# A change to a kernel

A Trainium2 kernel in Tile. Each change is traced through the code before it is run; then its result is given, and at the end why.

## The reference

~~~python
import numpy as np
import jax
import jax.numpy as jnp
def _softmax(x, axis=-1):
    return jax.nn.softmax(x, axis=axis)
def _gelu(x):
    return jax.nn.gelu(x, approximate=True)
def _silu(x):
    return jax.nn.silu(x)
def _sigmoid(x):
    return jax.nn.sigmoid(x)
def _layernorm(x, axis=-1, eps=1e-05):
    m = jnp.mean(x, axis=axis, keepdims=True)
    v = jnp.var(x, axis=axis, keepdims=True)
    return (x - m) / jnp.sqrt(v + eps)
def _scatter_add(tgt, idx, src, axis=0):
    return tgt.at[idx].add(src)
def _segment_sum(src, seg, n):
    return jax.ops.segment_sum(src, seg, n)
kernel_name = 'mk_cond_seq_d2_seqx_r4_95e627'
def setup_inputs(seed: int=0):
    np.random.seed(seed)
    _w = jnp.asarray
    def _rec_inputs():
        import jax
        import jax.numpy as jnp
        _rk = jax.random.key(seed)
        x = 1.648e-05 + 1 * jax.random.normal(jax.random.fold_in(_rk, 1), (4, 512, 288), jnp.float32)
        _lenS = 512 - jax.random.randint(jax.random.fold_in(_rk, 7), (4,), 0, max(1, 512 // 4) + 1, jnp.int32)
        _lenS2 = 512 - jax.random.randint(jax.random.fold_in(_rk, 8), (4,), 0, max(1, 512 // 4) + 1, jnp.int32)
        cond_1152 = 0.00914911 + 1.00357 * jax.random.normal(jax.random.fold_in(_rk, 11), (4, 288), jnp.float32)
        return (x, cond_1152)
    x, cond_1152 = _rec_inputs()
    def _L0_cond_setup():
        import jax, jax.numpy as jnp
        import numpy as np
        NUM_HEADS = 16
        NUM_EXPERTS = 4
        TOP_K = 2
        LN_EPS = 1e-06
        def _ln(h):
            mu = jnp.mean(h, axis=-1, keepdims=True)
            var = jnp.var(h, axis=-1, keepdims=True)
            return (h - mu) * jax.lax.rsqrt(var + LN_EPS)
        def _modulate(h, shift, scale):
            return h * (1.0 + scale[:, None, :]) + shift[:, None, :]
        key = jax.random.key(seed)
        ks = jax.random.split(key, 12)
        B, N, C = (8, 256, 288)
        H = 4 * C
        E = NUM_EXPERTS
        s = 0.02
        return {'x': jax.random.normal(ks[0], (B, N, C), jnp.float32), 'c': jax.random.normal(ks[1], (B, C), jnp.float32), 'w_adaln': jax.random.normal(ks[2], (C, 6 * C), jnp.float32) * s, 'b_adaln': jnp.zeros((6 * C,), jnp.float32), 'w_qkv': jax.random.normal(ks[3], (C, 3 * C), jnp.float32) * s, 'b_qkv': jnp.zeros((3 * C,), jnp.float32), 'w_proj': jax.random.normal(ks[4], (C, C), jnp.float32) * s, 'b_proj': jnp.zeros((C,), jnp.float32), 'w_gate': jax.random.normal(ks[5], (C, E), jnp.float32) * s, 'w1': jax.random.normal(ks[6], (E, C, H), jnp.float32) * s, 'b1': jnp.zeros((E, H), jnp.float32), 'w2': jax.random.normal(ks[7], (E, H, C), jnp.float32) * s, 'b2': jnp.zeros((E, C), jnp.float32)}
    _L0_cond_all = _L0_cond_setup()
    _L0_cond_in = {k: v for k, v in _L0_cond_all.items() if k in ('w_adaln', 'b_adaln', 'w_qkv', 'b_qkv', 'w_proj', 'b_proj', 'w_gate', 'w1', 'b1', 'w2', 'b2')}
    del _L0_cond_all
    def _L1_cond_setup():
        import jax, jax.numpy as jnp
        import numpy as np
        from jax.scipy.linalg import expm
        N, D, COND_DIM = (288, 64, 288)
        B, T = (16, 256)
        def _rotation(cond, W, b):
            v = jax.nn.silu(cond) @ W.T + b
            iu, ju = jnp.triu_indices(D, k=1)
            A = jnp.zeros((cond.shape[0], D, D), dtype=v.dtype)
            A = A.at[:, iu, ju].set(v).at[:, ju, iu].set(-v)
            return expm(A)
        key = jax.random.key(seed)
        k1, k2, k3, k4, k5 = jax.random.split(key, 5)
        x = jax.random.normal(k1, (B, T, N), dtype=jnp.float32)
        cond = jax.random.normal(k2, (B, COND_DIM), dtype=jnp.float32)
        P = jax.random.normal(k3, (N, D), dtype=jnp.float32)
        n_skew = D * (D - 1) // 2
        bound = 1.0 / np.sqrt(COND_DIM)
        W = jax.random.uniform(k4, (n_skew, COND_DIM), minval=-bound, maxval=bound, dtype=jnp.float32)
        b = jax.random.uniform(k5, (n_skew,), minval=-bound, maxval=bound, dtype=jnp.float32)
        return {'x': x, 'cond': cond, 'P': P, 'W': W, 'b': b}
    _L1_cond_all = _L1_cond_setup()
    _L1_cond_in = {k: v for k, v in _L1_cond_all.items() if k in ('P', 'W', 'b')}
    del _L1_cond_all
    return {'x': x, 'cond_1152': cond_1152, 'L0_cond_w_adaln': _L0_cond_in['w_adaln'], 'L0_cond_b_adaln': _L0_cond_in['b_adaln'], 'L0_cond_w_qkv': _L0_cond_in['w_qkv'], 'L0_cond_b_qkv': _L0_cond_in['b_qkv'], 'L0_cond_w_proj': _L0_cond_in['w_proj'], 'L0_cond_b_proj': _L0_cond_in['b_proj'], 'L0_cond_w_gate': _L0_cond_in['w_gate'], 'L0_cond_w1': _L0_cond_in['w1'], 'L0_cond_b1': _L0_cond_in['b1'], 'L0_cond_w2': _L0_cond_in['w2'], 'L0_cond_b2': _L0_cond_in['b2'], 'L1_cond_P': _L1_cond_in['P'], 'L1_cond_W': _L1_cond_in['W'], 'L1_cond_b': _L1_cond_in['b']}
def reference(x, cond_1152, L0_cond_w_adaln, L0_cond_b_adaln, L0_cond_w_qkv, L0_cond_b_qkv, L0_cond_w_proj, L0_cond_b_proj, L0_cond_w_gate, L0_cond_w1, L0_cond_b1, L0_cond_w2, L0_cond_b2, L1_cond_P, L1_cond_W, L1_cond_b):
    import jax
    import jax.numpy as jnp
    def _L0_cond_ref(x, c, w_adaln, b_adaln, w_qkv, b_qkv, w_proj, b_proj, w_gate, w1, b1, w2, b2):
        import jax, jax.numpy as jnp
        import numpy as np
        NUM_HEADS = 16
        NUM_EXPERTS = 4
        TOP_K = 2
        LN_EPS = 1e-06
        def _ln(h):
            mu = jnp.mean(h, axis=-1, keepdims=True)
            var = jnp.var(h, axis=-1, keepdims=True)
            return (h - mu) * jax.lax.rsqrt(var + LN_EPS)
        def _modulate(h, shift, scale):
            return h * (1.0 + scale[:, None, :]) + shift[:, None, :]
        B, N, C = x.shape
        nh = NUM_HEADS
        hd = C // nh
        mod = jax.nn.silu(c) @ w_adaln + b_adaln
        sh_msa, sc_msa, g_msa, sh_mlp, sc_mlp, g_mlp = jnp.split(mod, 6, axis=-1)
        h = _modulate(_ln(x), sh_msa, sc_msa)
        qkv = (h @ w_qkv + b_qkv).reshape(B, N, 3, nh, hd).transpose(2, 0, 3, 1, 4)
        q, k, v = (qkv[0], qkv[1], qkv[2])
        attn = jax.nn.softmax(jnp.einsum('bhqd,bhkd->bhqk', q, k) * hd ** (-0.5), axis=-1)
        o = jnp.einsum('bhqk,bhkd->bhqd', attn, v).transpose(0, 2, 1, 3).reshape(B, N, C)
        o = o @ w_proj + b_proj
        x = x + g_msa[:, None, :] * o
        xn = _modulate(_ln(x), sh_mlp, sc_mlp)
        xf = xn.reshape(-1, C)
        gate_logits = xf @ w_gate
        topk_logits, topk_idx = jax.lax.top_k(gate_logits, TOP_K)
        gates = jax.nn.softmax(topk_logits, axis=-1)
        cw = jnp.sum(jax.nn.one_hot(topk_idx, NUM_EXPERTS, dtype=xf.dtype) * gates[..., None], axis=1)
        hmid = jax.nn.gelu(jnp.einsum('tc,ech->eth', xf, w1) + b1[:, None, :], approximate=True)
        eo = jnp.einsum('eth,ehc->etc', hmid, w2) + b2[:, None, :]
        moe = jnp.einsum('te,etc->tc', cw, eo).reshape(B, N, C)
        return x + g_mlp[:, None, :] * moe
    def _L1_cond_ref(x, cond, P, W, b):
        import jax, jax.numpy as jnp
        import numpy as np
        from jax.scipy.linalg import expm
        N, D, COND_DIM = (288, 64, 288)
        B, T = (16, 256)
        def _rotation(cond, W, b):
            v = jax.nn.silu(cond) @ W.T + b
            iu, ju = jnp.triu_indices(D, k=1)
            A = jnp.zeros((cond.shape[0], D, D), dtype=v.dtype)
            A = A.at[:, iu, ju].set(v).at[:, ju, iu].set(-v)
            return expm(A)
        U, _ = jnp.linalg.qr(P)
        R = _rotation(cond, W, b)
        z = jnp.einsum('btn,nd->btd', x, U)
        z_rot = jnp.einsum('btd,bde->bte', z, R)
        x_rot = x + jnp.einsum('btd,nd->btn', z_rot - z, U)
        return x_rot
    x = _L0_cond_ref(x, cond_1152, L0_cond_w_adaln, L0_cond_b_adaln, L0_cond_w_qkv, L0_cond_b_qkv, L0_cond_w_proj, L0_cond_b_proj, L0_cond_w_gate, L0_cond_w1, L0_cond_b1, L0_cond_w2, L0_cond_b2)
    x = _L1_cond_ref(x, cond_1152, L1_cond_P, L1_cond_W, L1_cond_b)
    return x
~~~

## The kernel

This version passes the check below. Parts that the changes do not touch are left out, as marked.

~~~python
import math
from contextlib import ExitStack
import concourse.bass as bass
import concourse.tile as tile
from concourse import mybir
from concourse.bass import ds, ts
from concourse.masks import make_identity
from concourse._compat import with_exitstack
F32 = mybir.dt.float32
I32 = mybir.dt.int32
AF = mybir.ActivationFunctionType
ALU = mybir.AluOpType
# ... lines 13 to 22 left out
HALVES = 2
CAPS = (640, 576, 576, 512)
FIRST = (0, 640, 1216, 1792)
SLOTS = 2304
ROW = 288 + 2 * 4
# ... lines 28 to 52 left out
):
# ... lines 54 to 57 left out
    NT = N // P
# ... lines 59 to 61 left out
    E, _, H = w1.shape
    NF = H // P
    D = pT.shape[0]
    NV = br.shape[0]
# ... lines 66 to 170 left out
    with tc.tile_pool(name="skew", bufs=1, side="right") as skew, tc.tile_pool(
        name="ps_sk", bufs=1, space=PSUM
    ) as ps_sk:
        av = skew.tile([B, NV], F32, name="av")
        brs = skew.tile([B, NV], F32, name="brs")
        nc.sync.dma_start(out=brs, in_=br.partition_broadcast(B))
        NQ = 4
        QV = NV // NQ
        for i in range(NQ):
# ... lines 180 to 188 left out
            nc.vector.tensor_add(av[:, ts(i, QV)], pa, brs[:, ts(i, QV)])
# ... lines 190 to 196 left out
        um = skew.tile([D, B, D], F32, name="um")
        for b in range(B):
            nc.sync.dma_start(out=um[:, b, :], in_=up[b : b + 1])
        pt = ps_sk.tile([D, B, D], F32, name="pt")
        for b in range(B):
            nc.tensor.transpose(pt[:, b, :], um[:, b, :], ident[:D, :D])
        nc.vector.tensor_sub(A, um, pt)
# ... lines 204 to 475 left out
    with ExitStack() as s2:
# ... lines 477 to 481 left out
        dram = s2.enter_context(tc.tile_pool(name="dram", bufs=1, space=DRAM))
# ... lines 483 to 753 left out
):
# ... lines 755 to 758 left out
    NT = N // P
# ... lines 760 to 762 left out
    E, _, H = w1.shape
    NF = H // P
    D = pT.shape[0]
    NV = br.shape[0]
# ... lines 767 to 793 left out
    dram = ctx.enter_context(tc.tile_pool(name="dram", bufs=1, space=DRAM))
    slots = [dram.tile([SLOTS, ROW], F32, name=f"slots{h}") for h in range(HALVES)]
# ... lines 796 to 837 left out
    with ExitStack() as s1:
# ... lines 839 to 1003 left out
            nc.scalar.activation(
                dst[:, k, :],
                pt[:CC, :],
                AF.Identity,
                bias=modT[:, 2 * which, k, b : b + 1],
                scale=modT[:, 2 * which + 1, k, b : b + 1],
            )
        def clear_slots():
            def clear(h, i):
                nc.gpsimd.dma_start(out=slots[h][ts(i, P), :], in_=empty)
            return [
                lambda h=h, i=i: clear(h, i)
                for h in range(HALVES)
                for i in range(SLOTS // P)
            ]
        wg = rt.tile([P, E, C], F32, name="wg")
        def gate_vectors():
            rows = ada.tile([E, C], F32, name="wgrows")
            wgd = dram.tile([E, C], F32, name="wgd")
            def turn():
                pw = ps_m.tile([P, N], F32, tag="m", name="pwg")
                for k in range(NK):
                    nc.tensor.transpose(
                        pw[:E, ts(k, CC)], wgT[:, k, :], ident[:CC, :CC]
                    )
                nc.vector.tensor_copy(rows, pw[:E, :C])
            def spread():
                nc.sync.dma_start(out=wgd, in_=rows)
                nc.sync.dma_start(
                    out=wg.rearrange("p e c -> p (e c)"),
                    in_=wgd.rearrange("e c -> (e c)").partition_broadcast(P),
                )
            return [turn, spread]
        def other_modulation():
            rows = ada.tile([P, C], F32, name="modrows")
            mdr = dram.tile([4, B, C], F32, name="mdr")
            to = (gates[:, 0], modrow[:, 0], modrow[:, 1], gates[:, 1])
            def product():
                pr = ps_m.tile([P, N], F32, tag="m", name="pr")
                for k in range(NK):
                    for i in range(4):
                        nc.tensor.matmul(
                            pr[ts(i, HQ), :C],
                            scp[:, k, :],
                            wadb[:, k, ts(i, C)],
                            start=(k == 0),
                            stop=(k == NK - 1),
                        )
                nc.vector.tensor_add(rows, pr[:, :C], badr)
                one = rows[2 * HQ : 3 * HQ, :]
                nc.vector.tensor_scalar_add(one, one, 1.0)
            def spread():
                for i in range(4):
                    nc.sync.dma_start(out=mdr[i], in_=rows[i * HQ : i * HQ + B, :])
                    nc.sync.dma_start(out=to[i], in_=mdr[i].partition_broadcast(P))
            return [product, spread]
        def skew_matrices():
            width = NV // 4
            right.close()
            skew = right.enter_context(tc.tile_pool(name="skew", bufs=1, side="right"))
            um = skew.tile([D, B, D], F32, name="um")
            udr = dram.tile([D, B, D], F32, name="udr")
            wr = skew.tile([CC, NK, NV], F32, name="wr")
# ... lines 1067 to 1080 stand in the diff
                    )
            def product():
                pa = ps_m.tile([P, N], F32, tag="m", name="pa")
                for k in range(NK):
                    for i in range(4):
                        nc.tensor.matmul(
                            pa[ts(i, HQ), :width],
                            scp[:, k, :],
                            wr[:, k, ts(i, width)],
                            start=(k == 0),
                            stop=(k == NK - 1),
                        )
                nc.vector.tensor_add(row, pa[:, :width], brs)
            def stores(i, half):
                at, count = 0, 0
                for r in range(D - 1):
                    n = D - 1 - r
                    lo, hi = max(at, i * width), min(at + n, (i + 1) * width)
                    count += lo < hi
                    if lo < hi and count % 2 == half:
                        nc.sync.dma_start(
                            out=udr[r, :, ds(r + 1 + lo - at, hi - lo)],
                            in_=row[i * HQ : i * HQ + B, ds(lo - i * width, hi - lo)],
                        )
                    at += n
            def load():
                nc.sync.dma_start(out=um, in_=udr)
            def last():
                pt = ps_m.tile([P, N], F32, tag="m", name="ptA")
                for b in range(B):
                    nc.tensor.transpose(
                        pt[:D, ts(b, D)], um[:, b, :], ident[:D, :D]
                    )
                nc.vector.tensor_sub(
                    A.rearrange("p b d -> p (b d)"),
                    um.rearrange("p b d -> p (b d)"),
                    pt[:D, : B * D],
                )
                right.close()
            idle = [lambda: None]
            return (
                [loads]
                + idle * 2
                + [product]
                + [lambda i=i: stores(i // 2, i % 2) for i in range(8)]
                + [load]
                + idle * 2
                + [last]
            )
        def rotations():
            right.close()
            ep = right.enter_context(tc.tile_pool(name="ep", bufs=1, side="right"))
            fs = ep.tile([D, B], F32, name="fs")
            need = ep.tile([D, SQUARINGS_FAST, B], F32, name="need")
            shrink = ep.tile([D, B], F32, name="shrink")
            I4 = ep.tile([D, B, D], F32, name="I4")
            pw = ep.tile([D, 4, B, D], F32, name="pw")
            An = ep.tile([D, B, D], F32, name="An")
            X, Y = XY[:, 0], XY[:, 1]
            DEG = 4
            def flat(m):
                return m.rearrange("p b d -> p (b d)")
# ... lines 1143 to 1465 left out
        def normalize(n):
            b, g = divmod(n, NG)
            if g == 0:
                oTs[b] = rt.tile([P, NG, N], F32, tag="oT", name=f"oT{b}")
            oraw = rt.tile([P, N], F32, tag="oraw", name=f"oraw{n}", bufs=2)
            den = rt.tile([P, 2, N // HQ], F32, tag="den", name=f"den{n}", bufs=2)
            rr = rrows[n % 2]
            def first():
                nc.scalar.copy(oraw, avs[n])
                for h in range(4):
                    r = h * HQ + HD
                    nc.sync.dma_start(
                        out=den[ts(h, HQ), 0, :],
                        in_=oraw[r : r + 1, :].rearrange("o (p c) -> o p c", c=N // HQ),
                    )
            def reciprocals():
                nc.vector.reciprocal(den[:, 1, :], den[:, 0, :])
                nc.vector.tensor_reduce(stat[:, :, n : n + 1], den, AX.X, ALU.add)
                for h in range(4):
                    r = h * HQ + HD
                    nc.sync.dma_start(
                        out=rr[r : r + 1, :].rearrange("o (p c) -> o p c", c=N // HQ),
                        in_=den[ts(h, HQ), 1, :],
                    )
            def divide():
                rd = rt.tile([P, N], F32, tag="rd", name=f"rd{n}")
                nc.vector.stream_shuffle(rd, rr, [HD] * HQ)
                nc.vector.tensor_mul(oTs[b][:, g, :], oraw, rd)
            return first, reciprocals, divide
        def residual(b):
            gb = small.tile([P, C], F32, tag="gb", name=f"gb{b}", bufs=2)
            nc.gpsimd.tensor_tensor(gb, gates[:, 0, b, :], bp, ALU.mult)
            for t in range(NT):
                xt = xs[:, b * NT + t, :]
                nc.gpsimd.tensor_tensor(xt, xt, gb, ALU.add)
        def merge(b):
            def tile_of(t):
                po = ps_m.tile([P, C], F32, tag="m", name=f"po{b}{t}")
                for g in range(NG):
                    nc.tensor.matmul(
                        po,
                        oTs[b][:, g, ts(t, P)],
                        wp[:, g, :],
                        start=(g == 0),
                        stop=(g == NG - 1),
                    )
                xt = xs[:, b * NT + t, :]
                og = small.tile([P, C], F32, tag="og", name=f"og{b}{t}", bufs=2)
                nc.vector.tensor_mul(og, po, gates[:, 0, b, :])
                nc.vector.tensor_add(xt, xt, og)
            return [lambda t=t: tile_of(t) for t in range(NT)]
        def route(b):
            xr = rt.tile([P, NT, ROW], F32, tag="xr", name=f"xr{b}", bufs=B // HALVES)
            parts = statistics(b, 1)
            def norm():
                xh = normalized(b, 1, *parts)
                for t in range(NT):
                    nc.vector.tensor_mul(xh[:, t, :], xh[:, t, :], modrow[:, 1, b, :])
                    nc.vector.tensor_add(
                        xr[:, t, :C], xh[:, t, :], modrow[:, 0, b, :]
                    )
            return [norm] + choose(b, xr)
# ... lines 1528 to 1533 stand in the diff
            if b1 == 0:
                halves[h] = (
                    small.tile([P, 2, TH, E], F32, tag="kk", name=f"kk{h}", bufs=2),
                    small.tile([P, TH, 2, E], F32, tag="raw", name=f"raw{h}", bufs=2),
                    small.tile([P, TH, E], F32, tag="both", name=f"both{h}", bufs=2),
                    small.tile([P, TH + 1, E], F32, tag="sums", name=f"sums{h}", bufs=2),
                    [],
                )
            kk, raw, both, sums, xrs = halves[h]
            xrs.append(xr)
            k1, k2 = kk[:, 0, tiles, :], kk[:, 1, tiles, :]
            kept = []
            lg = small.tile([P, NT, E], F32, tag="lg", name=f"lg{b}")
            def logits(t):
                for e in range(E):
                    pr = small.tile([P, C], F32, tag="og", name=f"pl{b}{t}{e}", bufs=2)
                    nc.vector.scalar_tensor_tensor(
                        pr,
                        xr[:, t, :C],
                        1.0,
                        wg[:, e, :],
                        ALU.mult,
                        ALU.mult,
                        accum_out=lg[:, t, e : e + 1],
                    )
            def weights_of():
                def top(i, eq):
                    m = small.tile([P, NT], F32, tag=f"m{i}", name=f"m{i}{b}")
                    nc.vector.tensor_reduce(m, lg, AX.X, ALU.max)
                    nc.vector.tensor_tensor(
                        eq, lg, m.unsqueeze(2).to_broadcast([P, NT, E]), ALU.is_equal
                    )
                    nc.vector.tensor_mul(eq, eq, rank)
                    first = small.tile([P, NT], F32, tag=f"f{i}", name=f"f{i}{b}")
                    nc.vector.tensor_reduce(first, eq, AX.X, ALU.max)
                    nc.vector.tensor_tensor(
                        eq, eq, first.unsqueeze(2).to_broadcast([P, NT, E]), ALU.is_equal
                    )
                    return m
                m1 = top(1, k1)
                nc.vector.scalar_tensor_tensor(lg, k1, -3.0e38, lg, ALU.mult, ALU.add)
                m2 = top(2, k2)
                g2 = small.tile([P, NT], F32, tag="g2", name=f"g2{b}")
                nc.vector.tensor_sub(g2, m2, m1)
                nc.scalar.activation(g2, g2, AF.Exp)
                kept.append(g2)
            def gates_of():
                g2 = kept[0]
                g1 = small.tile([P, NT], F32, tag="g1", name=f"g1{b}")
                nc.vector.tensor_scalar_add(g1, g2, 1.0)
                nc.vector.reciprocal(g1, g1)
                nc.vector.tensor_mul(g2, g2, g1)
                nc.vector.tensor_add(both[:, tiles, :], k1, k2)
                if b1 == 0:
                    nc.vector.memset(sums[:, 0, :], 0.0)
                for t in range(b1 * NT, (b1 + 1) * NT):
                    nc.vector.tensor_add(sums[:, t + 1, :], sums[:, t, :], both[:, t, :])
                nc.vector.tensor_tensor(
                    raw[:, tiles, 1, :],
                    k2,
                    token2[:, tiles].unsqueeze(2).to_broadcast([P, NT, E]),
                    ALU.add,
# ... lines 1596 to 1605 left out
            def ranks_of():
                pc = ps_m.tile([P, N], F32, tag="m", name=f"pc{h}")
                pn = pc[:, TH * E : (TH + 1) * E]
                nc.tensor.matmul(
                    pc[:, : TH * E],
# ... lines 1611 to 1615 left out
                nc.tensor.matmul(
                    pc[:, : TH * E],
                    every,
                    sums[:, :TH, :].rearrange("p t e -> p (t e)"),
# ... lines 1620 to 1622 left out
                nc.tensor.matmul(pn, every, sums[:, TH, :], start=True, stop=True)
                def square(name):
                    return small.tile([P, E, E], F32, tag=name, name=f"{name}{h}", bufs=1)
                pos = small.tile([P, TH + 1, E], F32, tag="pos", name=f"pos{h}", bufs=1)
                nc.vector.tensor_copy(
                    pos.rearrange("p t e -> p (t e)"), pc[:, : (TH + 1) * E]
                )
                size = small.tile([P, E], F32, tag="size", name=f"size{h}", bufs=1)
                nc.vector.scalar_tensor_tensor(
                    size, pos[:, TH, :], float(E), tie, ALU.mult, ALU.add
# ... lines 1633 to 1651 left out
                        number[part, E : E + 1], number[part, half + 1 : half + 2]
                    )
                nc.vector.tensor_copy(brow[h], number)
                ends_ = small.tile([P, 2, E, E], F32, tag="ends", name=f"ends{h}", bufs=1)
                nc.vector.tensor_tensor(
                    ends_,
                    bounds,
                    has.rearrange("p r e -> p e r").unsqueeze(1).to_broadcast([P, 2, E, E]),
                    ALU.mult,
                )
                first_last = small.tile([P, 2, E], F32, tag="fl", name=f"fl{h}", bufs=1)
                nc.vector.tensor_reduce(first_last, ends_, AX.X, ALU.add)
                nc.vector.tensor_copy(lastslot[:, h], first_last[:, 1])
                nc.vector.tensor_add(nextslot[:, h], first_last[:, 0], pos[:, TH, :])
                kept.extend((pos, has, first_last[:, 0]))
            def by_rank():
                has = kept[2]
                of = small.tile([P, TH * 2, E, E], F32, tag="of", name=f"of{h}", bufs=1)
                nc.vector.tensor_tensor(
                    of,
                    raw.rearrange("p t k e -> p (t k) e")
                    .unsqueeze(2)
                    .to_broadcast([P, TH * 2, E, E]),
                    has.unsqueeze(1).to_broadcast([P, TH * 2, E, E]),
                    ALU.mult,
                )
                for i, xr_ in enumerate(xrs):
                    nc.vector.tensor_reduce(
                        xr_[:, :, C:],
                        of[:, ds(i * NT * 2, NT * 2)].rearrange(
                            "p (t k) r e -> p t (k r) e", k=2
                        ),
                        AX.X,
                        ALU.add,
                    )
                bias = small.tile([P, E, NF, E], F32, tag="bias", name=f"bias{h}", bufs=1)
                nc.vector.tensor_tensor(
                    bias,
                    b1s.rearrange("p e f -> p f e")
                    .unsqueeze(1)
                    .to_broadcast([P, E, NF, E]),
                    has.unsqueeze(2).to_broadcast([P, E, NF, E]),
                    ALU.mult,
                )
                nc.vector.tensor_reduce(b1r[:, h], bias, AX.X, ALU.add)
            def slots_of():
                pos, _, firsts = kept[1:]
                pos = pos[:, :TH, :]
                def all_(m):
                    return m.unsqueeze(1).to_broadcast([P, TH, E])
                nc.vector.tensor_tensor(pos, pos, all_(firsts), ALU.add)
                over = small.tile([P, 2, TH, E], F32, tag="over", name=f"over{h}", bufs=1)
                nc.vector.tensor_tensor(
                    over[:, 0], pos, all_(lastslot[:, h]), ALU.is_ge
                )
                nc.vector.scalar_tensor_tensor(
                    pos, over[:, 0], 1.0e6, pos, ALU.mult, ALU.add
                )
                nc.vector.tensor_tensor(
                    over, kk, pos.unsqueeze(1).to_broadcast([P, 2, TH, E]), ALU.mult
                )
                idx = small.tile([P, 2, TH], F32, tag="idx", name=f"idx{h}", bufs=1)
# ... lines 1714 to 1731 stand in the diff
                weights_of,
                gates_of,
            ] + ([ranks_of, by_rank, slots_of] if b1 == BH - 1 else [])
        NN = B * NG
        norm, turns, values = begin(0)
        shift_scale()
        norm()
        for piece in turns + project(0) + values:
            piece()
        ST = CAPS[0] // P
        NB = 2
        XROW = ROW - C + 3 * P
        TILES = (5, 5, 4, 4)
# ... lines 1745 to 1750 stand in the diff
            nc.sync.dma_start(out=xg[:, :n, : 2 * P], in_=rows[:, :, : 2 * P])
            for g in range(4):
                nc.sync.dma_start(
                    out=xg[:, :n, ds(2 * P + g * HQ, HQ)], in_=rows[:, :, 2 * P : C]
                )
            nc.sync.dma_start(out=xg[:, :n, 3 * P :], in_=rows[:, :, C:])
            return xg
        def take_slots(i, xg):
            h, r = divmod(i, E)
            n = TILES[r]
            weight = small.tile([P, ST], F32, tag="weight", name=f"weight{i}")
            place = small.tile([P, ST], I32, tag="place", name=f"place{i}")
            xgT = wx.tile([P, NK, CAPS[0]], F32, tag="xgT", name=f"xgT{i}")
            taken[i] = (weight, place, xgT)
            if r == 1:
                shared[h] = (
                    wx.tile([P, NK, 64], F32, tag="xgS", name=f"xgS{h}"),
                    wx.tile([P, NF, 64], F32, tag="hmS", name=f"hmS{h}"),
                )
            def ends():
                for to, at in ((weight, 3 * P), (place, 3 * P + E)):
                    if r == 1:
                        nc.scalar.copy(to[:, : n - 1], xg[:, : n - 1, at + r])
                        for half in range(2):
                            part = ts(half, P // 2)
                            nc.scalar.copy(
                                to[part, n - 1 : n], xg[part, n - 1, at + r + half : at + r + half + 1]
                            )
                    else:
                        nc.scalar.copy(to[:, :n], xg[:, :n, at + r])
                if r == 2:
                    nc.scalar.copy(xgT[:, :, :64], shared[h][0])
            def transpose(t):
                pt = ps_m.tile([P, NK, P], F32, tag="m", name=f"pt{i}{t}")
                for k in range(NK):
                    nc.tensor.transpose(pt[:, k, :], xg[:, t, ts(k, P)], ident)
                nc.scalar.copy(xgT[:, :, ds(t * P + (64 if r == 2 else 0), P)], pt)
                if r == 1 and t == n - 1:
                    nc.scalar.copy(shared[h][0], pt[:, :, 64:])
            return [ends] + [lambda t=t: transpose(t) for t in range(n)]
        shared = {}
        taken, wxs = {}, []
        def skew():
            beside[:0] = skew_matrices() + [exponentials]
        def exponentials():
            pieces = []
            for piece in rotations():
                pieces += [piece, lambda: None]
            beside[:0] = pieces
        def prefetch():
            wxs.append(
                ctx.enter_context(tc.tile_pool(name="wx", bufs=1, side="right"))
            )
        clears = clear_slots()
        def clear():
            for _ in range(HALVES * SLOTS // P // 4):
                clears.pop(0)()
        vectors = gate_vectors()
        beside = [lambda: None] + other_modulation() + vectors + [clear] * 4
        beside += [skew, prefetch]
        chain, basis = triangular()
        held, divides = [], {}
        def gather_oldest():
            n, t, es = held.pop(0)
# ... lines 1815 to 1818 left out
        def divide(n):
            if n in divides:
                divides[n].pop(0)()
        def column():
            chain.pop(0)()
        def also(step, *pieces):
            steps[step].extend(pieces)
        def routing(b):
            def start():
                norm, logits0, logits1, top, gates_, *end = route(b)
                also((1, 2), norm)
                also((1, 3), logits0)
                also((2, 0), logits1)
                also((2, 1), top)
                also((2, 2), gates_)
                if end:
                    also((3, 0), end[0])
                    also((3, 1), *end[1:])
            return start
        def beginning(b):
            def start():
                norm, turns, values = begin(b)
                also((2, 1), norm)
                also((2, 3), *turns[:2])
                also((3, 0), turns[2], values[0])
                also((3, 2), values[1])
                also((3, 3), *values[2:])
            return start
        for n in range(NN):
            b, g = divmod(n, NG)
            if g == 0:
                steps = {(i, t): [] for i in range(NG) for t in range(NT)}
                if b > 0:
                    merges = merge(b - 1)
                    also((0, 3), *merges[:2])
                    also((1, 1), *merges[2:], routing(b - 1))
                else:
                    for step in ((0, 3), (1, 1), (1, 2), (1, 3), (2, 0), (2, 2), (3, 1)):
                        also(step, column)
                if b + 1 < B:
                    also((1, 3), beginning(b + 1))
                also((0, 0), column)
                also((0, 1), column)
                also((1, 0), column)
                also((3, 2), column)
                also((3, 3), column)
                also((2, 3), lambda b=b: residual(b))
                for i in range(NG):
                    for t in (1, 2):
                        also((i, t), lambda n=n + i - 1: divide(n))
            if n + 1 < NN:
                query, key = project(n + 1)
                steps[g, int(g == 3)].insert(0, query)
                steps[g, 2].append(key)
            if n == NN - 1:
                wx = wxs[0]
                weights = [expert_weights(0)]
                xg0 = load_slots(0, a2, "hT", 1)
                takes = take_slots(0, xg0)
                also((3, 2), *takes[:3])
                also((3, 3), *takes[3:])
            for t in range(NT):
                held.append((n, t, weigh(n, t)))
                if len(held) > 1:
                    gather_oldest()
                for piece in steps[g, t]:
# ... lines 1885 to 1890 stand in the diff
            piece()
        last_merge = [
            lambda: divide(NN - 1),
            None,
            lambda: divide(NN - 1),
            None,
            *merge(B - 1),
        ]
    with ExitStack() as s2:
        ps_x = s2.enter_context(tc.tile_pool(name="ps_x", bufs=1, space=PSUM))
        turn_ = [0]
        def bank_pair(name):
            turn_[0] += 1
            if turn_[0] % 3:
                return ps_s.tile([P, 2, N], F32, tag="z", name=name)
            return ps_x.tile([P, 2, N], F32, tag="x", name=name)
        hp = s2.enter_context(tc.tile_pool(name="hp", bufs=2))
        fin = s2.enter_context(tc.tile_pool(name="fin", bufs=1))
        weights2 = [expert_weights2(0)]
        def second_bias(i, at):
            b2s = hp.tile([P, C], F32, tag="b2s", name=f"b2s{i}{at}", bufs=2)
            nc.gpsimd.indirect_dma_start(
                out=b2s,
                out_offset=None,
                in_=b2,
                in_offset=bass.IndirectOffsetOnAxis(
                    ap=brow[i // E][:, at : at + 1], axis=0
                ),
                bounds_check=E - 1,
                oob_is_err=False,
            )
            return b2s
        def subspace():
            for k in range(NK):
                pa = ps_m.tile([P, N], F32, tag="m", name=f"pu{k}")
                nc.tensor.matmul(
                    pa[:CC, : B * D],
                    uT[:D, ts(k, CC)],
                    XY[:, 0].rearrange("p b d -> p (b d)"),
                    start=True,
                    stop=True,
                )
                nc.vector.tensor_copy(
                    UR[:, k].rearrange("p b d -> p (b d)"), pa[:CC, : B * D]
                )
        def hidden(i):
            h, r = divmod(i, E)
            xgT = taken[i][2]
            w1s, w1r = weights[i]
            SB = CAPS[r] // NB
            hm = hp.tile([P, NF, CAPS[0]], F32, tag="hm", name=f"hm{i}", bufs=1)
            for f0 in range(0, NF, 2):
                phs = []
                for f in range(f0, min(f0 + 2, NF)):
                    ph = bank_pair(f"ph{i}{f}")
                    phs.append(ph)
                    for k in range(2):
                        for j in range(NB):
                            nc.tensor.matmul(
                                ph[:, j, :SB],
                                w1s[:, k, ts(f, P)],
                                xgT[:, k, ts(j, SB)],
# ... lines 1953 to 1979 left out
        def outputs(i):
# ... lines 1981 to 1999 left out
            for t, weight, place, b2s, parts in tiles:
# ... lines 2001 to 2017 left out
                nc.gpsimd.indirect_dma_start(
                    out=chosen[h],
                    out_offset=bass.IndirectOffsetOnAxis(
                        ap=place[:, t : t + 1], axis=0
                    ),
                    in_=y,
                    in_offset=None,
                    bounds_check=B * N // HALVES * 2 - 1,
                    oob_is_err=False,
# ... lines 2027 to 2084 left out
                b, t = divmod(2 * i, NT)
                nc.sync.dma_start(
                    out=out[b, ds(t * P, 2 * P), :].rearrange("(t p) c -> p t c", p=P),
                    in_=xi,
                )
            stages = (load, add, turn, project_, store)
            for n in range(len(pairs) + len(stages) - 1):
                for m in range(len(stages) - 1, -1, -1):
                    if 0 <= n - m < len(pairs):
                        stages[m](pairs[n - m])
                yield
        def all_fit():
            fit = fin.tile([P, 2, B * NG], F32, name="fit")
            for i, limit in enumerate((1.0e30, 1.0e20)):
                nc.vector.tensor_scalar(fit[:, i, :], stat[:, i, :], limit, None, ALU.is_lt)
            fits = fin.tile([P, 3], F32, name="fits")
            nc.vector.tensor_reduce(
                fits[:, 0:1], fit.rearrange("p i n -> p (i n)"), AX.X, ALU.add
            )
            room = fin.tile([P, HALVES, E], F32, name="room")
            nc.vector.tensor_tensor(
                room,
                nextslot,
                lastslot,
                ALU.is_le,
            )
            nc.vector.tensor_reduce(
                fits[:, 1:2], room.rearrange("p h e -> p (h e)"), AX.X, ALU.add
            )
            small_ = fin.tile([P, B + 1], F32, name="small_")
            nc.vector.tensor_scalar(
                small_, norms, THETA2 * 4.0**SQUARINGS_FAST, None, ALU.is_le
            )
            nc.vector.tensor_reduce(fits[:, 2:3], small_, AX.X, ALU.add)
            nc.vector.tensor_add(fits[:, 0:1], fits[:, 0:1], fits[:, 1:2])
            nc.vector.tensor_add(fits[:, 0:1], fits[:, 0:1], fits[:, 2:3])
            pf = ps_m.tile([P, N], F32, tag="m", name="pfit")
            nc.tensor.matmul(
                pf[:1, :1], fits[:, 0:1], every[:, 0:1], start=True, stop=True
            )
            nc.vector.tensor_scalar(
                flag,
                pf[:1, :1],
                float(P * (2 * B * NG + HALVES * E + B + 1)) - 0.5,
                None,
                ALU.is_lt,
            )
        hms, second = {}, {}
        half0 = finish(list(range(TT // HALVES // 2)))
        def last_routing():
            norm, *picks = route(B - 1)
            rest[:0] = [None, norm, *picks]
        ROUTING = 9
        rest = [*last_merge, last_routing] + chain
        ends = basis + [None, all_fit, subspace, None] + [lambda: next(half0, None)] * (TT // HALVES // 2 + 4)
        steps = HALVES * (E * NF + SLOTS // P)
        rest += [None] * (steps - ROUTING - len(rest) - len(ends)) + ends
        for i in range(HALVES * E):
            if i + 1 < HALVES * E:
                xg = load_slots(i + 1, hp, "xg", 1)
            r = i % E
            second[i] = [second_bias(i, at) for at in ((r, E) if r == 2 else (r,))]
# ... lines 2147 to 2152 stand in the diff
                take()
            for m, _ in enumerate(outputs(i)):
                if i + 1 < HALVES * E:
                    for _ in range(1 if m < 3 else 2):
                        if takes:
# ... lines 2158 to 2163 stand in the diff
            if piece:
                piece()
        for _ in finish(list(range(TT // HALVES // 2, TT // 2))):
            pass
def kernel_body(tc, *args):
    nc = tc.nc
    with tc.tile_pool(name="flagp", bufs=1) as flagp:
        flag = flagp.tile([1, 1], I32, name="flag")
        fast_path(tc, *args, flag)
        unfit = nc.values_load(flag[0:1, 0:1], min_val=0, max_val=1)
        with tc.If(unfit > 0):
            general_path(tc, *args)
_OUT = ((4, 512, 288), "float32")
def _laid_out(
    x,
    cond_1152,
    L0_cond_w_adaln,
    L0_cond_b_adaln,
    L0_cond_w_qkv,
    L0_cond_b_qkv,
    L0_cond_w_proj,
    L0_cond_b_proj,
    L0_cond_w_gate,
    L0_cond_w1,
    L0_cond_b1,
    L0_cond_w2,
    L0_cond_b2,
    L1_cond_P,
    L1_cond_W,
    L1_cond_b,
):
    import numpy as np
    C = 288
    w = np.asarray(L0_cond_w_qkv)
    wqk = np.zeros((C, 2, 16, 32), w.dtype)
    wqk[..., :HD] = w[:, : 2 * C].reshape(C, 2, 16, HD)
    b = np.asarray(L0_cond_b_qkv)
    bqk = np.zeros((2, 4, 4, 32), b.dtype)
    bqk[..., :HD] = b[: 2 * C].reshape(2, 4, 4, HD)
    bqk[1, :, :, HD] = 1.0
    wp = np.zeros((16, 32, C), np.asarray(L0_cond_w_proj).dtype)
    wp[:, :HD] = np.asarray(L0_cond_w_proj).reshape(16, HD, C)
    return {
        "x": x,
        "cT": np.asarray(cond_1152).T.reshape(3, 96, 4).transpose(1, 0, 2),
        "w_adaln": L0_cond_w_adaln,
        "b_adaln": L0_cond_b_adaln,
        "b_adalnT": np.asarray(L0_cond_b_adaln).reshape(6, 3, 96).transpose(2, 0, 1),
        "w_qk": wqk.reshape(C, 2, 512),
        "b_qk": bqk.reshape(2, 4, 128).transpose(2, 0, 1),
        "w_v": w[:, 2 * C :],
        "b_v": b[2 * C :],
        "w_proj": wp.reshape(4, 128, C),
        "b_proj": L0_cond_b_proj,
        "w_gate": np.asarray(L0_cond_w_gate).reshape(3, 96, 4).transpose(1, 0, 2),
        "w1": L0_cond_w1,
        "b1T": np.asarray(L0_cond_b1).reshape(4, 9, 128).transpose(2, 0, 1),
        "w2": L0_cond_w2,
        "b2": L0_cond_b2,
        "pT": np.asarray(L1_cond_P).T,
        "wrT": np.asarray(L1_cond_W).T,
        "br": L1_cond_b,
# ... lines 2226 to 2244 left out
~~~

## The check

Each version is built for the chip and then run in the instruction-level simulator with its race detector on. The run must end, and the outputs must be finite and agree with the reference within bounds. A version can fail by a data race, a semaphore race, a deadlock, NaN or inf, wrong values, a read of memory that it has not written, or a refusal by the build. The simulator fills memory that was never written with NaN and refuses most reads of bytes that still belong to an earlier tile. Tile gives a tile its slot at its first write; tiles of one tag take their slots in the order in which the code first writes them, while other ready work may be reordered; a deadlock over slots is found when the kernel is built.

## Change 1, to the kernel above

~~~diff
--- before.py
+++ after.py
@@ -1067,14 +1067,15 @@
             brs = skew.tile([P, width], F32, name="brs")
             row = skew.tile([P, width], F32, name="row")
             def loads():
-                nc.vector.memset(um, 0.0)
-                nc.sync.dma_start(out=udr, in_=um)
-                nc.vector.memset(brs, 0.0)
                 for i in range(4):
                     nc.sync.dma_start(
                         out=wr[:, :, ts(i, width)],
                         in_=wrT[:, ts(i, width)].rearrange("(k p) f -> p k f", p=CC),
                     )
+                nc.gpsimd.memset(um, 0.0)
+                nc.sync.dma_start(out=udr, in_=um)
+                nc.gpsimd.memset(brs, 0.0)
+                for i in range(4):
                     nc.sync.dma_start(
                         out=brs[i * HQ : i * HQ + B, :],
                         in_=br[ts(i, width)].partition_broadcast(B),
@@ -1528,6 +1529,10 @@
         BH = B // HALVES
         TH = BH * NT
         halves = {}
+        scatters = []
+        def scatter_next():
+            if scatters:
+                scatters.pop(0)()
         def choose(b, xr):
             h, b1 = divmod(b, BH)
             tiles = ds(b1 * NT, NT)
@@ -1714,18 +1719,20 @@
                 nc.vector.tensor_reduce(idx, over, AX.X, ALU.add)
                 where = small.tile([P, 2, TH], I32, tag="where", name=f"where{h}", bufs=2)
                 nc.vector.tensor_copy(where, idx)
-                for t in range(TH):
-                    for i in range(2):
-                        nc.gpsimd.indirect_dma_start(
-                            out=slots[h],
-                            out_offset=bass.IndirectOffsetOnAxis(
-                                ap=where[:, i, t : t + 1], axis=0
-                            ),
-                            in_=xrs[t // NT][:, t % NT, :],
-                            in_offset=None,
-                            bounds_check=SLOTS - 1,
-                            oob_is_err=False,
-                        )
+                def scatter(t, i):
+                    nc.gpsimd.indirect_dma_start(
+                        out=slots[h],
+                        out_offset=bass.IndirectOffsetOnAxis(
+                            ap=where[:, i, t : t + 1], axis=0
+                        ),
+                        in_=xrs[t // NT][:, t % NT, :],
+                        in_offset=None,
+                        bounds_check=SLOTS - 1,
+                        oob_is_err=False,
+                    )
+                scatters.extend(
+                    lambda t=t, i=i: scatter(t, i) for t in range(TH) for i in range(2)
+                )
             return [
                 lambda: (logits(0), logits(1)),
                 lambda: (logits(2), logits(3)),
@@ -1745,6 +1752,7 @@
         LOADED = (0, CAPS[0], FIRST[2] + 64, FIRST[3])
         def load_slots(i, pool, tag, bufs):
             h, r = divmod(i, E)
+            assert i != E or not scatters, len(scatters)
             n = TILES[r]
             xg = pool.tile([P, ST, XROW], F32, tag=tag, name=f"xg{i}", bufs=bufs)
             rows = slots[h][ds(LOADED[r], n * P), :].rearrange("(t p) c -> p t c", p=P)
@@ -1885,6 +1893,7 @@
                     piece()
                 if beside:
                     beside.pop(0)()
+                scatter_next()
         while held:
             gather_oldest()
         for piece in beside:
@@ -2147,6 +2156,7 @@
             for _ in hidden(i):
                 if rest and (piece := rest.pop(0)):
                     piece()
+                scatter_next()
             if i + 1 < HALVES * E:
                 weights.append(expert_weights(i + 1))
                 take, *takes = take_slots(i + 1, xg)
@@ -2158,6 +2168,7 @@
                             takes.pop(0)()
                 if rest and (piece := rest.pop(0)):
                     piece()
+                scatter_next()
             if i + 1 < HALVES * E:
                 weights2.append(expert_weights2(i + 1))
         for piece in rest:
~~~

### Trace

1. The hunks, in order.
 - `loads()` in `skew_matrices`: the `wr` loads are issued first. The zero fills of `um` and `brs` move from `nc.vector.memset` to `nc.gpsimd.memset`. The `brs` row loads get their own loop.
 - A new list `scatters` and a helper `scatter_next()` that pops one closure.
 - `slots_of`: the 16 indirect scatters into `slots[h]` are no longer issued there but appended as closures over `where`, `xrs` and `h`.
 - `load_slots`: `assert i != E or not scatters`.
 - One `scatter_next()` per `(n, t)` step of the attention loop, one per step of `hidden(i)`, and one per step of `outputs(i)`.

2. `loads()`. GpSimd may write SBUF, and `um` and `brs` are SBUF tiles of pool `skew`, so both memsets are legal. `nc.sync.dma_start(out=udr, in_=um)` still follows the fill of `um`. The `brs` row loads still follow the fill of `brs` in code order, and Tile tracks the overlap as a write after a write. `wr` is a separate tile, and `product` still reads it later. `load()` rewrites `um` from `udr` after `stores`, as before. A Pool memset is bound to take the port pair shared with VectorE at times, but that costs time only. Closed.

3. Sizes for the scatter count. `x` is (4, 512, 288), so B = 4 and NT = 512 / 128 = 4. The step keys reach `(3, 3)`, and `w_qk` has 512 columns laid out as `(4, 128, C)` groups in `w_proj`, so NG = 4 and NN = 16. `BH = B // HALVES` = 2 and `TH = BH * NT` = 8. `scatters.extend(... for t in range(TH) for i in range(2))` therefore appends 16 closures per half.

4. When is half 0's list filled? `choose` adds `[ranks_of, by_rank, slots_of]` only if `b1 == BH - 1`, which for half 0 is b = 1. `routing(b - 1)` is queued in the block b = 2 at `(1, 1)`. Its `start` does `also((3, 1), *end[1:])`, so `by_rank` and `slots_of` run at b = 2, g = 3, t = 1. `scatter_next()` sits after the pieces of the same step, so the first scatter is issued at that very step.

5. The drain, by hand.
 - b = 2, g = 3: t = 1, 2, 3 gives 3 scatters.
 - b = 3, g = 0: 4 more, total 7.
 - b = 3, g = 1: total 11.
 - b = 3, g = 2: total 15.
 - b = 3, g = 3 is n = 15, and its t = 0 would issue number 16.

6. Who reads `slots[0]` first? In the n loop: `if n == NN - 1:` then `xg0 = load_slots(0, a2, "hT", 1)`. This stands before `for t in range(NT)` of n = 15. `load_slots` issues its `nc.sync.dma_start(out=xg[:, :n, : 2 * P], in_=rows...)` at once, in the call, and not as a deferred piece. At that point 15 of 16 scatters have been issued. The sixteenth, (t = 7, i = 1), comes at the end of step (3, 0), after the load in code order.

7. Does anything hold the load back? The new assert fires only when `i == E`, that is for i = 4; for i = 0 it is true whatever the length of `scatters`. Tile derives dependencies from the order of the code, so the late scatter becomes a write after a read: the load finishes, then the scatter lands. It is ordered, hence no race, and there is no cycle. The order is simply the wrong one.

8. What is lost? Closure 16 writes `xrs[1][:, 3, :]` at `where[:, 1, 7]`: the second choice of the 128 tokens in the last tile of batch 1. `load_slots(0)` reads rows 0 to 639 (`LOADED[0]` = 0, `TILES[0]` = 5), the segment of the rank 0 expert. Positions accumulate over the token tiles through `sums`, so these rows lie near the end of that expert's filled segment and inside the 640, as the passing kernel's fit implies. Rank 0 is the fullest expert under the `size` ordering, so with four experts about a quarter or more of 128 second choices fall there, about 30 rows. Those rows of `xg0` hold what `clear` wrote, `empty`. The other ranks are read by `load_slots(1)` and later, traced in the second stage after scatter 16, and are intact.

9. What do the missing rows do downstream? `take_slots` takes `weight` and `place` from those rows. `outputs` scatters `y` to `chosen[h]` at `place`, with `bounds_check` and `oob_is_err=False`. For the missing pairs no row carries their place, so about 30 rows of `chosen[0]` get no write from the slot that should supply them. The contents of `empty` and any fill of `chosen` are in left out lines. In the design as printed every (token, choice) pair that fits is written once, so a prior fill would not be needed. `chosen` being unfilled would make `finish` read NaN; a zero fill would instead give finite wrong values.

10. Does `all_fit` notice? It compares `nextslot` with `lastslot`, `stat` and `norms`, all computed from counts and not from rows loaded. The flag stays 0 and the general path does not overwrite the output.

11. Does deferral break tile lifetimes? `xr` has `bufs=B // HALVES` = 2, so `xr2` takes the slot of `xr0`, first written by `norm` at b = 3, step (1, 2). The scatters reading `xr0` are the first 8, and 3 + 4 + 2 = 9 have been issued before that step. No deadlock there. `where` has bufs 2 and one per half. Closed.

12. Half 1. `rest` begins with 8 entries of `last_merge`, then `last_routing`, which inserts `None`, `norm` and seven picks, so `slots_of` is entry 18. Scatters run over steps 18 to 33. Expert steps are 9 + 5, 9 + 4, 9 + 5, so `load_slots(4)` at the start of i = 3 comes after step 41. The list is empty and the assert passes. Batch 3's `xr` takes `xr1`'s slot long after scatter 16.

13. Clears. The four `clear` calls issue 9 fills each through `beside`, ahead of the `skew` entry, in the early steps of batch 0, long before b = 2, g = 3. They precede every scatter. Closed.

14. Weighing. The one fault is certain on every schedule: `load_slots(0)` is one step too early for the last scatter of half 0, and the assert misses it because it tests only i = 4. The build and the semaphores are unaffected. The symptom is either NaN from never written rows of `chosen`, or finite errors in about 30 tokens if left out lines fill it. Since all rows of `chosen` are normally written, a fill is improbable, and `finish` should read the simulator's NaN. The forecast is NaN, with wrong values as the second possibility.

Verdict before the run: it produces NaN or inf (chance of passing: 4 in 100).

### Result

The version produced NaN or inf.

~~~text
NonfiniteError: chosen0_87 has 11520 nan elements, 7.8125%
~~~

## Trying a fix

Steps 5 to 8 of the trace found this fault: `load_slots(0, ...)` precedes scatter 16. The 11520 NaN elements of `chosen0_87` are 40 rows of 288, out of 512 rows read; step 8 estimated about 30. The assert omits i = 0.

~~~diff
--- before.py
+++ after.py
@@ -1753,5 +1753,5 @@
         def load_slots(i, pool, tag, bufs):
             h, r = divmod(i, E)
-            assert i != E or not scatters, len(scatters)
+            assert i % E or not scatters, len(scatters)
             n = TILES[r]
             xg = pool.tile([P, ST, XROW], F32, tag=tag, name=f"xg{i}", bufs=bufs)
@@ -1882,4 +1882,6 @@
                 wx = wxs[0]
                 weights = [expert_weights(0)]
+                while scatters:
+                    scatter_next()
                 xg0 = load_slots(0, a2, "hT", 1)
                 takes = take_slots(0, xg0)
~~~

The loop issues the one scatter left before `load_slots(0, ...)`, so Tile orders the load after all 16 writes. No tile is added, and scatter 16 depends only on work already issued. The assert now covers i = 0 and i = 4; half 1 empties at step 33, before step 41. The remaining risk is a second fault that the NaN hid, which seems small. Chance of passing: 94 in 100.

The patched version passed the check.

The pass confirms that scatter 16 was the only obstacle this check met. The patch cures the fault: the list of half 0's scatters is empty before its first load, and only that one scatter moves forward. The other deferred scatters stay deferred. The forecast's steps 33 and 41 rest partly on yields in left-out lines of `hidden` and `outputs`; the stricter assert was not tested alone. The patched version was not run on a chip.

## Why change 1 failed

The rule comes from the code: every scatter of a half must be issued before that half's first `load_slots`, since a scatter's rows come from `where` and may lie in any rank's segment, and Tile keeps the code order of accesses that overlap: a scatter that is issued later waits for the read. Before the change, `slots_of` issued all 16 in place, long before n = 15. On a chip the values would be wrong too: the program order itself is wrong, so the 40 rows of `chosen[0]` would hold whatever bytes were there before (not run).

The trace in hindsight. The forecast was right. Steps 5 and 6 decided it, and both hold. Step 10 is wrong in one phrase: `stat` is not computed from counts but reduced from `den` in `normalize`, the softmax denominators and their reciprocals; of the inputs to `all_fit` only `nextslot` and `lastslot` are shown to come from the counts. Step 8's "about 30 rows" was an estimate resting on left-out rank code. Step 9 left open whether `chosen` is filled beforehand; the NaN settles that those rows were not written. Step 10's claim that the flag stays 0 was not tested by the failing run. The patched version passed with the two stages otherwise as traced, which agrees with the recounts in steps 11 to 13.

To carry over. When immediate writes become closures drained one per step, count the drain up to every reader's issue point, the first prefetch included, and see whether the added assert covers that reader.
